# A change to a kernel

A Trainium2 kernel in raw Bass. Each change is traced through the code before it is run; then its result is given, and at the end why.

## The inputs

From the reference program:

~~~python
kernel_name = 'mk_gnn_preln_d2_gnn_r8_3218f6'
~~~

The reference program's inputs, by name, type and shape:

~~~text
x: float32 [2500, 512]
src: int32 [40000]
dst: int32 [40000]
L0_gnn_weight: float32 [512, 512]
L0_gnn_bias: float32 [512]
L1_gnn_Wq: float32 [2, 512, 512]
L1_gnn_bq: float32 [2, 512]
L1_gnn_Wk: float32 [2, 512, 512]
L1_gnn_Wv: float32 [2, 512, 512]
L1_gnn_Wo: float32 [2, 512, 512]
L1_gnn_bo: float32 [2, 512]
L1_gnn_W1: float32 [2, 256, 512]
L1_gnn_b1: float32 [2, 256]
L1_gnn_W2: float32 [2, 512, 256]
L1_gnn_b2: float32 [2, 512]
L1_gnn_g1: float32 [2, 512]
L1_gnn_beta1: float32 [2, 512]
L1_gnn_g2: float32 [2, 512]
L1_gnn_beta2: float32 [2, 512]
L1_gnn_ln_g: float32 [512]
L1_gnn_ln_b: float32 [512]
~~~

## The kernel

This version passes the check below. Parts that the changes do not touch are left out, as marked.

~~~python
from contextlib import ExitStack
import concourse.bass as bass
from concourse import mybir
F32 = mybir.dt.float32
F16 = mybir.dt.float16
BF16 = mybir.dt.bfloat16
I32 = mybir.dt.int32
U32 = mybir.dt.uint32
U16 = mybir.dt.uint16
ALU = mybir.AluOpType
ACT = mybir.ActivationFunctionType
AXX = mybir.AxisListType.X
N = 2500
E = 40000
D = 512
H = 8
DH = D // H
# ... lines 18 to 20 left out
SCALING = float(DH) ** -0.5
P = 125
NT = N // P
FC = D // 128
HC = FF // 128
BANK = 512
EP = 125
NCOL = E // EP
GC = 2
NG = NCOL // GC
GE = GC * EP
# ... lines 32 to 48 stand in the diff
NCH = N // CH
KC = 500
SB = 3
TB = 3
HEAD0 = 6
NKC = N // KC
BPC = KC // P
UNITS = NT * H
LAG = 3
PROBS = 3
BY_DMA = (0, 2, 4)
BY_PE = tuple(k for k in range(NKC) if k not in BY_DMA)
HIGH_BY = {0: "POOL", 2: "POOL", 4: "ACT"}
LOW_BY = {0: "POOL", 2: "POOL", 4: "POOL"}
PB = 2
STAGES = 3
ACROSS = 4
# ... lines 66 to 74 left out
def apart(engine, waits_met):
    engine.sem_inc(waits_met, 1)
CUTS = ((0, 112), (112, 125))
BOTH = 16 * len(CUTS)
def load_rows(engine, tile, rows, landed):
    for p0, p1 in CUTS:
        engine.dma_start(tile[p0:p1], rows[p0:p1]).then_inc(landed, 16)
# ... lines 82 to 85 left out
    def __init__(self, engine, semaphore, base=0):
        self.engine, self.semaphore, self.base, self.n = engine, semaphore, base, 0
    def done(self, instruction):
        instruction.then_inc(self.semaphore, 1)
        self.n += 1
    def wait(self, but=0):
        self.engine.wait_ge(self.semaphore, self.base + self.n - but)
def gnn_kernel(nc, x, src_cols, dst_cols, src_runs, dst_runs, w0, bias0, wq, wk, wv, wo, w1, w2,
               vectors, lng, lnb, out):
    top = ExitStack()
    def sem(name):
        return top.enter_context(nc.semaphore(name))
    def dram(name, shape, dt):
        return nc.dram_tensor(name, shape, dt, kind="Internal").ap()
    def psum(ctx, name, shape, dt=F32):
        return ctx.enter_context(nc.psum_tensor(name, shape, dt))
    def sb(ctx, name, shape, dt=F32):
        return ctx.enter_context(nc.sbuf_tensor(name, shape, dt))
    counts = dram("counts", [TABLE, 1], U16)
# ... lines 105 to 112 left out
    with top:
        identity = sb(top, "identity", [128, 128])
        eps_col = sb(top, "eps_col", [128, 1])
        consts_ready = sem("consts_ready")
        dve_steps = sem("dve_steps")
        waits_met = sem("waits_met")
        xt = sb(top, "xt", [128, FC, N])
        vec = sb(top, "vec", [128, 30])
        keys = sb(top, "keys", [128, H, N], F16)
        values = sb(top, "values", [P, H, NT, 2 * DH], F16)
        first_heads, last_heads, straight = sem("first_heads"), sem("last_heads"), sem("straight")
        front(nc, sem, psum, sb, locals())
        transformer(nc, sem, psum, sb, locals())
def front(nc, sem, psum, sb, g):
    x, w0, bias0, xt = g["x"], g["w0"], g["bias0"], g["xt"]
    src_cols, dst_cols, src_runs, dst_runs = g["src_cols"], g["dst_cols"], g["src_runs"], g["dst_runs"]
    counts, bias_rows, x1_rows = g["counts"], g["bias_rows"], g["x1_rows"]
    pair_flat, deg_flat = g["pair_flat"], g["deg_flat"]
    identity, eps_col, consts_ready = g["identity"], g["eps_col"], g["consts_ready"]
    vec, q_tiles, k_heads, v_heads = g["vec"], g["q_tiles"], g["k_heads"], g["v_heads"]
    keys, values = g["keys"], g["values"]
    first_heads, last_heads, straight = g["first_heads"], g["last_heads"], g["straight"]
    XR = 4
    STAGED = NT - 1
    APART = 17
    dve_steps, waits_met = g["dve_steps"], g["waits_met"]
# ... lines 139 to 149 stand in the diff
        hw_rooms = (keys[0:P, H // 2:H, :].rearrange("p h n -> p (h n)")[:, 0:2 * 9 * D].bitcast(F32),
                    values[:, H // 2:H, :, :].rearrange("p h t e -> p (h t e)").bitcast(F32))
        hw_tiles = [room.rearrange("p (t d) -> p t d", d=D)[:, t, :] for room, n in zip(hw_rooms, (9, 10)) for t in range(n)]
        hw_tiles.append(sb(ctx, "hw_last", [P, D])[:, :])
        def hw(t):
            return hw_tiles[t]
        norm = sb(ctx, "norm", [P, NT])
        cell = sb(ctx, "cell", [EP, NCOL], U32)
        count = sb(ctx, "count", [EP, NCOL], U16)
        needed_i = sb(ctx, "needed_i", [1, NT], I32)
# ... lines 160 to 166 stand in the diff
        x1_rstd = sb(ctx, "x1_rstd", [P, 1])
# ... lines 168 to 201 stand in the diff
            deg_root = sb(first, "deg_root", [P, NT])
            stats = sb(first, "stats", [P, NT, 6])
            mv = sb(first, "mv", [P, NT, 2])
            root = sb(first, "root", [P, NT])
            rstd = sb(first, "rstd", [P, NT])
            shift = sb(first, "shift", [P, NT])
        with ExitStack() as second:
            bias = [sb(second, f"edge_bias{b}", [P, N]) for b in range(2)]
            xr = [sb(second, f"x_ring{r}", [P, D]) for r in range(XR)]
            weights = dict(wq=g["wq"], wk=g["wk"], wv=g["wv"])
            projection_weights(sb, second, weights)
            bq8 = sb(second, "bq8", [128, FC])
            qf = sb(second, "qf", [128, FC, P])
            q_both = [sb(second, f"q_both{b}", [128, FC, 2, P], F16) for b in range(2)]
            k_hi = [sb(second, f"k_hi{b}", [128, FC, P], F16) for b in range(2)]
            k_lo = [sb(second, f"k_lo{b}", [128, FC, P], F16) for b in range(2)]
# ... lines 218 to 224 stand in the diff
        turn_ps = [psum(ctx, f"turn_ps{b}", [128, BANK]) for b in range(2)]
        agg_ps = [psum(ctx, f"agg_ps{b}", [128, BANK]) for b in range(2)]
        x1_ps = psum(ctx, "x1_ps", [128, BANK])
        edges_loaded = sem("edges_loaded")
# ... lines 229 to 235 stand in the diff
        zeroed = sem("zeroed")
        ramps_ready = sem("ramps_ready")
        rows_loaded = [sem("rows_loaded0"), sem("rows_loaded1")]
# ... lines 239 to 241 left out
        cells_ready = sem("cells_ready")
        onehots_ready = sem("onehots_ready")
        onehots_used = sem("onehots_used")
        deg_ready = sem("deg_ready")
        deg_stored = sem("deg_stored")
        deg_loaded = sem("deg_loaded")
        needed_ready = sem("needed_ready")
        needed_turned = sem("needed_turned")
        variances_ready = sem("variances_ready")
        roots_ready = sem("roots_ready")
        scales_ready = sem("scales_ready")
        norm_ready = sem("norm_ready")
        h_ready = sem("h_ready")
        h_turned = sem("h_turned")
        ht_ready = sem("ht_ready")
        hw_summed = sem("hw_summed")
        hw_ready = sem("hw_ready")
        first_done = sem("first_done")
# ... lines 260 to 272 left out
        weights_loaded = sem("weights0_loaded")
# ... lines 274 to 276 left out
        q_high, k_high, v_high = sem("q0_high"), sem("k0_high"), sem("v0_high")
        q_low, k_low, v_low = sem("q0_low"), sem("k0_low"), sem("v0_low")
        qkv_stored = [sem("qkv0_stored0"), sem("qkv0_stored1")]
        QKV = 6 * 16 + BOTH
        x1_var = sem("x1_var")
        x1_rooted = sem("x1_rooted")
        x1_scaled = sem("x1_scaled")
# ... lines 284 to 289 stand in the diff
                load_rows(sp, dst_run_i[:, :], dst_runs, runs_loaded)
                load_rows(sp, src_run_i[:, :], src_runs, runs_loaded)
                load_rows(sp, dst_i[:, :], dst_cols, edges_loaded)
                load_rows(sp, src_i[:, :], src_cols, edges_loaded)
# ... lines 294 to 308 stand in the diff
                    sp.wait_ge(bias_ready, NKC * (t + 1))
                    store_rows(sp, bias_rows[t * P:(t + 1) * P, :], bias[t % 2][:, :], bias_stored[t % 2])
                def store_x1(t):
                    sp.wait_ge(x1_ready, t + 1)
                    store_rows(sp, x1_rows[:, t * D:(t + 1) * D], xr[t % XR][:, :], x1_stored[t % XR])
                def store_q(t):
                    b = t % 2
                    sp.wait_ge(q_low, t + 1)
                    for odd in range(2):
                        sp.dma_start(q_tiles[t * DH:(t + 1) * DH, :].rearrange("d (c o x) -> d o c x", o=2, c=FC)[:, odd, :, :],
                                     q_both[b][64 * odd:64 * odd + 64, :, :, :].rearrange("p c s n -> p c (s n)")
                                     ).then_inc(qkv_stored[b], 16)
                def store_k(t):
                    b = t % 2
                    sp.wait_ge(k_low, t + 1)
                    for part, tile in ((0, k_hi[b]), (1, k_lo[b])):
                        for odd in range(2):
                            rows_of = k_heads[:, t * P:(t + 1) * P].rearrange("(c o s d) n -> o s d c n", c=FC, o=2, s=2)
                            sp.dma_start(rows_of[odd, part, :, :, :], tile[64 * odd:64 * odd + 64, :, :]).then_inc(qkv_stored[b], 16)
                def store_v(t):
                    sp.wait_ge(v_low, t + 1)
                    store_rows(sp, v_heads[:, t * 2 * DH:(t + 1) * 2 * DH].rearrange("(h p) e -> p h e", h=H), v_both[t % 2][:, :, :],
                               qkv_stored[t % 2])
                def keys_back(heads, landed):
                    for h in heads:
                        sp.dma_start(keys[:, h, 0:STAGED * P], k_heads[h * 128:(h + 1) * 128, 0:STAGED * P]).then_inc(landed, 16)
# ... lines 335 to 347 left out
                def load_parts(t):
                    last_group = sp.value_load(needed_i[0:1, t:t + 1], min_val=1, max_val=NG)
# ... lines 350 to 352 left out
                    for side in range(SIDES):
                        at = slice(side * N, (side + 1) * N)
                        load_rows(sp, parts[t % 2][:, at], counts_rows[t * P:(t + 1) * P, at], parts_loaded[t % 2])
# ... lines 356 to 365 stand in the diff
                    if t >= 3:
                        store_q(t - 3)
                        store_k(t - 3)
                    store_x1(t - 2)
                    if t >= 3:
                        store_v(t - 3)
# ... lines 372 to 378 left out
                for t in range(APART, NT):
# ... lines 380 to 385 left out
                    store_q(t - 2)
                    store_k(t - 2)
                    store_v(t - 2)
# ... lines 389 to 394 stand in the diff
                for b in range(2):
                    sp.wait_ge(qkv_stored[b], QKV * len(range(b, STAGED, 2)))
                keys_back(range(2), first_heads)
# ... lines 398 to 409 left out
                for b in range(2):
                    sp.wait_ge(bias_stored[b], BOTH * NT // 2)
                sp.wait_ge(qkv_stored[(NT - 1) % 2], QKV * (STAGED // 2) + 32)
                for r in range(XR):
                    sp.wait_ge(x1_stored[r], BOTH * NT // XR)
                sp.wait_ge(straight, 4 * 16 + BOTH)
            @block.gpsimd
            def _(pool):
                pool.memset(identity[:, :], 0.0).then_inc(consts_ready, 1)
                pool.memset(eps_col[:, :], EPS).then_inc(consts_ready, 1)
                pool.wait_ge(consts_ready, 2)
                pool.affine_select(out=identity[:, :], in_=identity[:, :], compare_op=ALU.not_equal, fill=1.0,
# ... lines 422 to 441 stand in the diff
                    for c in range(q * GC, (q + 1) * GC):
                        pool.indirect_dma_start(counts, bass.IndirectOffsetOnAxis(cell[:, c:c + 1], 0),
                                                count[:, c:c + 1], None, compute_op=ALU.add).then_inc(group_writes[n], 16)
                for n in range(SIDES):
                    pool.wait_ge(group_writes[n], 16 * GC * NG // SIDES)
                    pool.sem_inc(groups_landed, 1)
            @block.vector
            def _(dve):
# ... lines 450 to 455 stand in the diff
                        own = slice((c // GC) * GE, (c // GC + 1) * GE)
                        after = GE - EP - (c % GC) * EP
# ... lines 458 to 475 stand in the diff
                                         ALU.mult, ALU.add).then_inc(pairs_ready, 1)
                dve.wait_ge(edges_loaded, 2 * BOTH)
# ... lines 478 to 544 stand in the diff
                    steps.wait()
                    steps.done(dve.scalar_tensor_tensor(xr[r][:, :], conv[:, :], 0.0, xr[r][:, :], ALU.max, ALU.add))
                    steps.wait()
                    dve.sem_inc(x1_ready, 1)
                    steps.done(dve.bn_stats(x1_stats[:, :], xr[r][:, :]))
                    steps.wait()
# ... lines 551 to 555 left out
                    steps.wait()
                    dve.scalar_tensor_tensor(x1_shift[:, :], x1_mv[:, 0:1], -1.0, x1_rstd[:, :], ALU.mult, ALU.mult
                                             ).then_inc(x1_scaled, 1)
                def low_q(t):
                    b = t % 2
                    dve.wait_ge(q_high, t + 1)
                    dve.tensor_tensor(q_both[b][:, :, 1, :], qf[:, :, :], q_both[b][:, :, 0, :], ALU.subtract).then_inc(q_low, 1)
# ... lines 563 to 567 left out
                def low_v(t):
                    b = t % 2
                    dve.wait_ge(v_high, t + 1)
                    dve.tensor_tensor(v_both[b][:, :, DH:2 * DH], v_ps[:, :].rearrange("p (h d) -> p h d", h=H),
                                      v_both[b][:, :, 0:DH], ALU.subtract).then_inc(v_low, 1)
                def piece(k):
                    return slice(k * KC, (k + 1) * KC)
                def merge(t):
                    b = t % 2
                    dve.wait_ge(parts_loaded[b], SIDES * BOTH * (t // 2 + 1))
                    if t >= 2:
                        dve.wait_ge(bias_ready, NKC * (t - 1))
                    for k in range(NKC):
                        dve.tensor_tensor(cnt[b][:, piece(k)], parts[b][:, piece(k)], parts[b][:, N + k * KC:N + (k + 1) * KC],
                                          ALU.add).then_inc(merged, 1)
                def least(t):
                    b = t % 2
                    dve.wait_ge(merged, NKC * (t + 1))
                    if t >= 2:
                        dve.wait_ge(bias_stored[b], BOTH * (t // 2))
                    for k in range(NKC):
                        dve.tensor_scalar(bias[b][:, piece(k)], cnt[b][:, piece(k)], 1.0, None, ALU.max).then_inc(least_ready, 1)
                def mask(t):
                    b = t % 2
                    dve.wait_ge(log_ready, 2 * (t + 1))
                    for k in range(NKC):
# ... lines 594 to 599 stand in the diff
                    least(t)
                    if t >= 1:
                        low_q(t - 1)
# ... lines 603 to 615 left out
                    low_q(t)
                    low_k(t)
                    low_v(t)
# ... lines 619 to 632 stand in the diff
                act.dma_start(deg_col[:, :], deg_flat[0:N, :].rearrange("(t p) o -> p (t o)", p=P),
# ... lines 634 to 653 stand in the diff
                    if u >= 2:
                        act.wait_ge(cnt_t_used, u - 1)
                    act.copy(turned_sb[u % 2][0:P, :], turn_ps[u % 2][0:P, 0:KC]).then_inc(cnt_t_ready, 1)
                def logarithm(t):
                    act.wait_ge(least_ready, NKC * (t + 1))
                    act.activation(bias[t % 2][:, :], bias[t % 2][:, :], ACT.Ln).then_inc(log_ready, 1)
                def absent(t):
                    act.wait_ge(cnt_turned, NKC * (t + 1))
                    act.wait_ge(least_ready, NKC * (t + 1))
                    act.activation(cnt[t % 2][:, :], cnt[t % 2][:, :], ACT.Relu, bias=1.0, scale=-1.0).then_inc(log_ready, 1)
                def normalise(t):
                    act.wait_ge(x1_var, t + 1)
                    act.activation(x1_root[:, :], x1_mv[:, 1:2], ACT.Sqrt, bias=eps_col[0:P, :]).then_inc(x1_rooted, 1)
                    act.wait_ge(x1_scaled, t + 1)
                    act.activation(h[t % 2][:, :], xr[t % XR][:, :], ACT.Relu,
                                   bias=x1_shift[:, :], scale=x1_rstd[:, :]).then_inc(x1_h, 1)
                def keep_turned(t):
                    if t == 0:
                        act.wait_ge(zeroed, 16 * ZDMAS)
                    act.wait_ge(x1_turned, t + 1)
                    act.copy(xt[:, :, t * P:(t + 1) * P],
                             x1_ps[:, 0:FC * P].rearrange("p (c n) -> p c n", c=FC)).then_inc(xt_ready, 1)
                def high_q(t):
# ... lines 677 to 680 left out
                    for o in range(FC):
                        act.activation(qf[:, o, :], q_ps[:, o * P:(o + 1) * P], ACT.Identity,
                                       bias=bq8[:, o:o + 1], scale=SCALING).then_inc(q_scaled, 1)
# ... lines 684 to 730 left out
            def _(pe):
                for q in range(QP):
                    pe.wait_ge(onehots_ready, 2 * (q + 1))
                    for c in range(QC):
                        mm = pe.matmul(deg_ps[:, :], lhsT=onehot_hi[q % 2][:, c, :], rhs=onehot_lo[q % 2][:, c, :],
# ... lines 736 to 761 stand in the diff
                    pe.wait_ge(merged, u + 1)
                    if u >= 2:
                        pe.wait_ge(cnt_t_ready, u - 1)
                    for j in range(BPC):
                        at = (k * BPC + j) * P
                        mm = pe.transpose(turn_ps[u % 2][0:P, j * P:(j + 1) * P], cnt[t % 2][:, at:at + P], identity[0:P, 0:P])
                    mm.then_inc(cnt_turned, 1)
                def add(t, k):
# ... lines 770 to 773 left out
                    for j in range(BPC):
                        s = k * BPC + j
                        mm = pe.matmul(agg_ps[t % 2][0:P, :], lhsT=turned_sb[u % 2][0:P, j * P:(j + 1) * P],
                                       rhs=hw(s), start=(s == 0), stop=(s == NT - 1))
                    mm.then_inc(cnt_t_used, 1)
                def turn_x1(t):
                    pe.wait_ge(x1_h, t + 1)
                    for c in range(FC):
                        mm = pe.transpose(x1_ps[:, c * P:(c + 1) * P], h[t % 2][:, c * 128:(c + 1) * 128], identity[0:P, 0:P])
                    mm.then_inc(x1_turned, 1)
                def project(t, name, ps, summed, read, count):
# ... lines 785 to 789 left out
                    for o in range(FC):
                        for k in range(FC):
                            mm = pe.matmul(ps[:, o * P:(o + 1) * P], lhsT=weights[name][:, k, o * 128:(o + 1) * 128],
# ... lines 793 to 841 left out
        weights = ctx.enter_context(ExitStack())
# ... lines 843 to 861 left out
def load_weights(engine, g, layer, qkv_weights):
    for name in ("wq", "wk", "wv"):
        engine.dma_start(g[name + "_sb"][:, :, :].rearrange("p c d -> p (c d)"), g[name][layer * 128:(layer + 1) * 128, :]
                         ).then_inc(qkv_weights, 16)
def projections(nc, sem, psum, sb, g, layer):
    xt, keys, values, vec, q_tiles = g["xt"], g["keys"], g["values"], g["vec"], g["q_tiles"]
    wq_sb, wk_sb, wv_sb = g["wq_sb"], g["wk_sb"], g["wv_sb"]
    gain, shift = g["last_gain"], g["last_shift"]
    VB = 2
# ... lines 871 to 989 left out
    xt, keys, values, vec, q_tiles = g["xt"], g["keys"], g["values"], g["vec"], g["q_tiles"]
    bias_rows, identity, stats = g["bias_rows"], g["identity"], g["stats"]
# ... lines 992 to 996 left out
        bias = [sb(ctx, f"mask{b}", [P, N]) for b in range(2)]
# ... lines 998 to 1356 left out
    xt, vec, eps_col, stats = g["xt"], g["vec"], g["eps_col"], g["stats"]
    AHEAD = 2
# ... lines 1359 to 1361 left out
        mv = sb(ctx, "bn_mv", [128, FC, 2])
        root = sb(ctx, "bn_root", [128, FC])
# ... lines 1364 to 1499 left out
def final_norm(nc, sem, psum, sb, g):
    xt, x1, lng_sb, identity, eps_col, out = g["xt"], g["x1_back"], g["lng_sb"], g["identity"], g["eps_col"], g["out"]
    gain, shift = g["last_gain"], g["last_shift"]
    GROUP, BANKS, ROWS = 4, 8, 6
    with ExitStack() as ctx:
        rows = [sb(ctx, f"ln_rows{r}", [P, D]) for r in range(ROWS)]
        stats = sb(ctx, "ln_stats", [P, NT, 6])
        mv = sb(ctx, "ln_mv", [P, NT, 2])
        root = sb(ctx, "ln_root", [P, NT])
        rstd = sb(ctx, "ln_rstd", [P, NT])
        turn_ps = [psum(ctx, f"ln_turn{r}", [P, BANK]) for r in range(BANKS)]
# ... lines 1511 to 1594 left out
    def columns(v):
        layers, f = v.shape
        return v.reshape(layers, f // 128, 128).transpose(0, 2, 1).reshape(layers * 128, f // 128)
# ... lines 1598 to 1620 left out
~~~

## The check

Each version is built for the chip and then run in the instruction-level simulator with its race detector on. The run must end, and the outputs must be finite and agree with the reference within bounds. A version can fail by a data race, a semaphore race, a deadlock, NaN or inf, wrong values, a read of memory that it has not written, or a refusal by the build. The simulator fills memory that was never written with NaN and refuses most reads of bytes that still belong to an earlier tile. The race detector takes semaphore waits and drains, with what follows from them, as order. Queue order serves between TensorE's matmuls and transposes, except in the row-tile case below; on another engine it does not order a compute instruction's write after an earlier compute instruction's read, whatever the distance. It also counts as data races, when nothing orders them, two engines on one PSUM bank and 32-partition quadrant, reads included; two matmuls from different row tiles of one tiling mode into one bank and quadrant; and two Pool instructions in which different Q7 cores both read or both write the same 16 partitions, the cores being counted from each operand's start partition. A wait on an engine's compute instruction covers its earlier compute instructions. Most reads of SBUF or PSUM bytes last written under another tensor's name are refused, padding included.

## Change 1, to the kernel above

~~~diff
--- before.py
+++ after.py
@@ -32,17 +32,17 @@
 PER_ROW = 4
 NB = NG // PER_ROW
 BC = PER_ROW * GC
-LATER = 4096.0
-EARLY = 2
-AHEAD = 5
+LATER = 1024.0
 SIDES = 2
 ROW = SIDES * N
-SAVED = 4
+SPARE = SIDES * GE
 ZCOLS = 12216
 ZREP = 2
 ZDMAS = 8
-TABLE = 128 * ZCOLS * ZDMAS
-assert TABLE >= N * ROW + SIDES * GE
+ZCELLS = 128 * ZCOLS
+TABLE = ZCELLS * ZDMAS
+assert TABLE >= SPARE + N * ROW
+GATED = 6
 MASKED = -1.0e30
 FLOOR = -1.0e20
 CH = 250
@@ -139,11 +139,15 @@
     HI, LO = 40, 64
     QP = 8
     QC = NCOL // QP
-    HALVES = 2
-    TH = NT // HALVES
-    counts_rows = counts[0:N * ROW, :].rearrange("(n m) o -> n (m o)", m=ROW)
-    counts_flat = counts.rearrange("(p a) o -> p (a o)", p=128)
-    zeros = xt[:, :, :].rearrange("p c n -> p (c n)")[:, 0:ZCOLS // ZREP // 2]
+    LC = -(-NCOL // 128)
+    NEEDED = LC * 128
+    XPARTS = 2
+    XT = NT // XPARTS
+    LEAST_AT, NEEDED_AT = 4, 9
+    counts_rows = counts[SPARE:SPARE + N * ROW, :].rearrange("(n m) o -> n (m o)", m=ROW)
+    xt_flat = xt[:, :, :].rearrange("p c n -> p (c n)")
+    zeros = xt_flat[:, 0:ZCOLS // ZREP // 2]
+    w0_sb = xt_flat[:, ZCOLS // ZREP // 2:ZCOLS // ZREP // 2 + FC * D].rearrange("p (c d) -> p c d", c=FC)
     with ExitStack() as ctx:
         parts = [keys[0:P, 2 * b:2 * b + 2, :].rearrange("p h n -> p (h n)").bitcast(U16)[:, 0:ROW] for b in range(2)]
         cnt = [values[:, 2 * b:2 * b + 2, :, :].rearrange("p h t e -> p (h t e)").bitcast(F32)[:, 0:N] for b in range(2)]
@@ -160,7 +164,6 @@
         h = [sb(ctx, f"h{b}", [P, D]) for b in range(2)]
         turned_sb = [sb(ctx, f"turned{b}", [128, KC]) for b in range(2)]
         bias0_sb = sb(ctx, "bias0_sb", [P, D])
-        conv = sb(ctx, "conv", [P, D])
         x1_stats = sb(ctx, "x1_stats", [P, 6])
         x1_mv = sb(ctx, "x1_mv", [P, 2])
         x1_root = sb(ctx, "x1_root", [P, 1])
@@ -168,34 +171,42 @@
         x1_shift = sb(ctx, "x1_shift", [P, 1])
         with ExitStack() as first:
             x_sb = sb(first, "x_sb", [P, NT, D])
-            room = keys[:, 0:H // 2, :].rearrange("p h n -> p (h n)")
-            w0_sb = room[:, 0:2 * FC * D].bitcast(F32).rearrange("p (c d) -> p c d", c=FC)
-            room = room[0:EP, 2 * FC * D:].bitcast(BF16)
+            room = keys[0:EP, 0:H // 2, :].rearrange("p h n -> p (h n)").bitcast(BF16)
             onehot_lo = [room[:, b * QC * LO:(b + 1) * QC * LO].rearrange("p (c w) -> p c w", w=LO) for b in range(2)]
             room = values[:, 0:H // 2, :, :].rearrange("p h t e -> p (h t e)").bitcast(BF16)
             onehot_hi = [room[:, b * QC * HI:(b + 1) * QC * HI].rearrange("p (c w) -> p c w", w=HI) for b in range(2)]
-            below = room[:, 2 * QC * HI:2 * QC * HI + TH * NCOL].rearrange("p (t c) -> p t c", t=TH)
-            earlier = sb(first, "earlier", [EP, 2 * GE - EP])
             src_i = sb(first, "src_i", [EP, NCOL], I32)
             dst_i = sb(first, "dst_i", [EP, NCOL], I32)
             digit_i = sb(first, "digit_i", [EP, 2, NCOL], I32)
             digit = sb(first, "digit", [EP, 2, NCOL], BF16)
             ramp_i = sb(first, "ramp_i", [EP, LO], I32)
             ramp = sb(first, "ramp", [EP, LO], BF16)
-            pair = sb(first, "pair", [EP, NCOL])
             spare_i = sb(first, "spare_i", [EP, NCOL], I32)
             side_i = sb(first, "side_i", [EP, NCOL], I32)
-            home = sb(first, "home", [EP, NCOL])
-            to_spare = sb(first, "to_spare", [EP, NCOL])
             group_i = sb(first, "group_i", [EP, NCOL], I32)
             src_run_i = sb(first, "src_run_i", [EP, NCOL], I32)
             dst_run_i = sb(first, "dst_run_i", [EP, NCOL], I32)
             pair_run = sb(first, "pair_run", [EP, NCOL])
+            block_i = sb(first, "block_i", [1, ZDMAS], I32)
+            block_start = sb(first, "block_start", [1, ZDMAS])
+            step16 = sb(first, "step16", [1, ZDMAS])
+            most = sb(first, "most", [1, 1])
+            reached_blocks = sb(first, "reached_blocks", [1, ZDMAS])
+            zeros_due = sb(first, "zeros_due", [1, GATED])
+            zeros_due_i = sb(first, "zeros_due_i", [1, GATED], I32)
+            pair = sb(first, "pair", [EP, NCOL])
+            home = sb(first, "home", [EP, NCOL])
+            to_spare = sb(first, "to_spare", [EP, NCOL])
+            earlier = sb(first, "earlier", [EP, 2 * GE - EP], BF16)
             pair_row = [sb(first, f"pair_row{b}", [EP, PER_ROW * GE]) for b in range(2)]
             matches = [sb(first, f"matches{r}", [EP, GE], BF16) for r in range(2)]
-            tally = sb(first, "tally", [EP, NCOL])
+            tally = [sb(first, f"tally{b}", [EP, BC]) for b in range(2)]
             moved = sb(first, "moved", [EP, BC])
-            needed = sb(first, "needed", [EP, NT])
+            dst_f = sb(first, "dst_f", [EP, NCOL])
+            least_col = sb(first, "least_col", [128, LC])
+            tile_end_i = sb(first, "tile_end_i", [NT, 1], I32)
+            tile_end = sb(first, "tile_end", [NT, 1])
+            below = sb(first, "below", [NT, NCOL])
             needed_col = sb(first, "needed_col", [NT, 1])
             deg_sb = sb(first, "deg_sb", [HI, LO])
             deg_col = sb(first, "deg_col", [P, NT])
@@ -218,7 +229,8 @@
             v_both = [sb(second, f"v_both{b}", [P, H, 2 * DH], F16) for b in range(2)]
         with ExitStack() as first:
             deg_ps = psum(first, "deg_ps", [HI, LO])
-            needed_ps = psum(first, "needed_ps", [NT, 2 * 128])
+            needed_ps = psum(first, "needed_ps", [128, BANK])
+            least_ps = psum(first, "least_ps", [NT, BANK])
         q_ps = psum(ctx, "q_ps", [128, BANK])
         k_ps = psum(ctx, "k_ps", [128, BANK])
         v_ps = psum(ctx, "v_ps", [P, BANK])
@@ -229,7 +241,7 @@
         runs_loaded = sem("runs_loaded")
         pairs_ready = sem("pairs_ready")
         pairs_stored = sem("pairs_stored")
-        x_loaded = sem("x_loaded")
+        x_loaded = [sem(f"x_loaded{q}") for q in range(XPARTS)]
         w0_loaded = sem("w0_loaded")
         bias0_loaded = sem("bias0_loaded")
         zeros_ready = sem("zeros_ready")
@@ -284,6 +296,9 @@
         x1_h = sem("x1_h")
         x1_turned = sem("x1_turned")
         xt_ready = sem("xt_ready")
+        zero_rows = zeros.bitcast(U16).unsqueeze(1).broadcast_to([128, ZREP, ZCOLS // ZREP])
+        def zero_block(k):
+            return counts[k * ZCELLS:(k + 1) * ZCELLS, :].rearrange("(p r c) o -> p r (c o)", p=128, r=ZREP)
         with nc.Block() as block:
             @block.sync
             def _(sp):
@@ -294,15 +309,20 @@
                 sp.wait_ge(pairs_ready, 1)
                 store_rows(sp, pair_flat.rearrange("o (p c) -> (o p) c", p=EP), pair_run[:, :], pairs_stored)
                 sp.wait_ge(pairs_stored, BOTH)
-                for k in range(NB):
+                def load_pairs(k):
                     if k >= 2:
                         sp.wait_ge(rows_used, k - 1)
                     at = slice(k * PER_ROW * GE, (k + 1) * PER_ROW * GE)
                     load_rows(sp, pair_row[k % 2][:, :], pair_flat[:, at].broadcast_to([EP, PER_ROW * GE]), rows_loaded[k % 2])
+                load_pairs(0)
+                for k in range(1, ZDMAS):
+                    load_pairs(k)
+                    sp.wait_ge(zeroed, 16 * k)
+                    sp.dma_start(zero_block(k), zero_rows).then_inc(zeroed, 16)
                 sp.dma_start(bias0_sb[:, :], bias0.broadcast_to([P, D])).then_inc(bias0_loaded, 16)
                 sp.dma_start(vec[:, :], g["vectors"][0:128, :]).then_inc(vec_loaded, 16)
-                sp.wait_ge(needed_ready, 3)
-                sp.wait_ge(first_done, 1)
+                for k in range(ZDMAS, NB):
+                    load_pairs(k)
                 def load_x(t):
                     load_rows(sp, xr[t % XR][:, :], x[t * P:(t + 1) * P, :], x_back[t % XR])
                 def store_bias(t):
@@ -356,10 +376,14 @@
                 def room_for_x(t):
                     sp.wait_ge(x1_stored[t % XR], BOTH * (t // XR))
                     sp.wait_ge(x1_h, t - XR + 1)
+                sp.wait_ge(onehots_used, QP)
+                sp.wait_ge(needed_ready, 4)
+                sp.wait_ge(zeroed, 16 * ZDMAS)
                 load_parts(0)
-                load_weights(sp, weights, 0, weights_loaded)
+                sp.wait_ge(first_done, 1)
                 for t in range(XR - 1):
                     load_x(t)
+                load_weights(sp, weights, 0, weights_loaded)
                 load_parts(1)
                 for t in range(2, APART):
                     store_bias(t - 2)
@@ -389,6 +413,9 @@
                     store_bias(t - 1)
                     store_x1(t - 1)
                     load_parts(t)
+                store_q(NT - 2)
+                store_k(NT - 2)
+                store_v(NT - 2)
                 store_q(NT - 2)
                 store_k(NT - 2)
                 store_v(NT - 2)
@@ -422,20 +449,29 @@
                                    base=0, pattern=[[-1, 128]], channel_multiplier=1).then_inc(consts_ready, 1)
                 pool.iota(spare_i[:, :], pattern=[[0, NG // SIDES], [GE, SIDES], [EP, GC]], base=0,
                           channel_multiplier=1).then_inc(ramps_ready, 1)
-                pool.memset(earlier[:, :], 1.0 + LATER).then_inc(ramps_ready, 1)
+                pool.memset(earlier[:, :], LATER).then_inc(ramps_ready, 1)
                 pool.wait_ge(ramps_ready, 2)
                 pool.affine_select(out=earlier[:, :], in_=earlier[:, :], compare_op=ALU.is_gt, fill=1.0,
                                    base=GE - EP, pattern=[[-1, 2 * GE - EP]], channel_multiplier=1
                                    ).then_inc(ramps_ready, 1)
                 pool.iota(ramp_i[:, :], pattern=[[1, LO]], base=0, channel_multiplier=0).then_inc(ramps_ready, 1)
-                pool.iota(side_i[:, :], pattern=[[0, NG // SIDES], [N, SIDES], [0, GC]], base=0,
+                pool.iota(side_i[:, :], pattern=[[0, NG // SIDES], [N, SIDES], [0, GC]], base=SPARE,
                           channel_multiplier=0).then_inc(ramps_ready, 1)
+                pool.iota(block_i[:, :], pattern=[[1, ZDMAS]], base=0, channel_multiplier=0).then_inc(ramps_ready, 1)
+                pool.memset(step16[:, :], 16.0).then_inc(ramps_ready, 1)
+                pool.iota(tile_end_i[:, :], pattern=[[0, 1]], base=P, channel_multiplier=P).then_inc(ramps_ready, 1)
                 pool.iota(group_i[:, :], pattern=[[1, NG], [0, GC]], base=1, channel_multiplier=0).then_inc(ramps_ready, 1)
-                pool.wait_ge(zeroed, 16 * ZDMAS)
                 for q in range(NG):
                     n, turn = q % SIDES, q // SIDES
                     if q % PER_ROW == 0:
-                        pool.wait_ge(cells_ready, q // PER_ROW + 1)
+                        k = q // PER_ROW
+                        pool.wait_ge(cells_ready, k + 1)
+                        if k < GATED:
+                            blocks = pool.value_load(zeros_due_i[0:1, k:k + 1], min_val=16, max_val=16 * ZDMAS)
+                            pool.wait_ge(zeroed, blocks)
+                            apart(pool, waits_met)
+                        elif k == GATED:
+                            pool.wait_ge(zeroed, 16 * ZDMAS)
                     if turn > 0:
                         pool.wait_ge(group_writes[n], 16 * GC * turn)
                         pool.sem_inc(groups_landed, 1)
@@ -450,6 +486,9 @@
                 steps = Steps(dve, dve_steps)
                 def tallies(k):
                     dve.wait_ge(rows_loaded[k % 2], BOTH * (k // 2 + 1))
+                    here = tally[k % 2]
+                    if k < GATED:
+                        steps.done(dve.tensor_reduce(most[:, :], pair_row[k % 2][0:1, :], AXX, ALU.max))
                     for c in range(BC):
                         if c >= 2:
                             steps.wait(but=1)
@@ -458,18 +497,50 @@
                         at = k * BC + c
                         steps.done(dve.scalar_tensor_tensor(
                             matches[c % 2][:, :], pair_row[k % 2][:, own], pair[:, at:at + 1],
-                            earlier[:, after:after + GE], ALU.is_equal, ALU.mult, accum_out=tally[:, at:at + 1]))
+                            earlier[:, after:after + GE], ALU.is_equal, ALU.mult, accum_out=here[:, c:c + 1]))
                     steps.wait()
                     dve.sem_inc(rows_used, 1)
                     at = slice(k * BC, (k + 1) * BC)
-                    steps.done(dve.scalar_tensor_tensor(moved[:, :], tally[:, at], LATER - 0.5, to_spare[:, at],
+                    steps.done(dve.scalar_tensor_tensor(moved[:, :], here[:, :], LATER - 0.5, to_spare[:, at],
                                                         ALU.is_gt, ALU.mult))
-                    steps.done(dve.scalar_tensor_tensor(count[:, at], tally[:, at], LATER - 0.5, tally[:, at],
+                    steps.done(dve.scalar_tensor_tensor(count[:, at], here[:, :], LATER - 0.5, here[:, :],
                                                         ALU.is_lt, ALU.mult))
-                    steps.wait(but=1)
+                    if k < GATED:
+                        steps.done(dve.scalar_tensor_tensor(
+                            reached_blocks[:, :], block_start[:, :], most[:, :], step16[:, :],
+                            ALU.is_le, ALU.mult, accum_out=zeros_due[:, k:k + 1]))
+                        steps.wait()
+                        steps.done(dve.tensor_copy(zeros_due_i[:, k:k + 1], zeros_due[:, k:k + 1]))
+                    else:
+                        steps.wait(but=1)
                     steps.done(dve.tensor_tensor(cell[:, at], moved[:, :], home[:, at], ALU.add))
                     steps.wait()
                     dve.sem_inc(cells_ready, 1)
+                def onehots(q):
+                    if q >= 2:
+                        dve.wait_ge(onehots_used, q - 1)
+                    for d, (hot, width) in enumerate(((onehot_hi, HI), (onehot_lo, LO))):
+                        dve.tensor_tensor(hot[q % 2][:, :, :],
+                                          digit[:, d, q * QC:(q + 1) * QC].unsqueeze(2).broadcast_to([EP, QC, width]),
+                                          ramp[:, 0:width].unsqueeze(1).broadcast_to([EP, QC, width]),
+                                          ALU.is_equal).then_inc(onehots_ready, 1)
+                def least_nodes():
+                    dve.wait_ge(needed_turned, 1)
+                    full = NCOL // 128
+                    steps.done(dve.tensor_reduce(least_col[:, 0:full], needed_ps[:, 0:full * 128].rearrange(
+                        "p (j e) -> p j e", e=128)[:, :, 0:EP], AXX, ALU.min))
+                    steps.done(dve.tensor_reduce(least_col[0:NCOL % 128, full:full + 1],
+                                                 needed_ps[0:NCOL % 128, full * 128:full * 128 + EP], AXX, ALU.min))
+                    steps.wait()
+                    dve.sem_inc(needed_ready, 1)
+                def last_groups():
+                    dve.wait_ge(needed_turned, 2)
+                    steps.done(dve.scalar_tensor_tensor(below[:, :], least_ps[:, 0:NCOL], tile_end[:, :],
+                                                        group_i[0:NT, :], ALU.is_lt, ALU.mult))
+                    steps.wait()
+                    steps.done(dve.tensor_reduce(needed_col[:, :], below[:, :], AXX, ALU.max))
+                    steps.wait()
+                    dve.sem_inc(needed_ready, 1)
                 dve.memset(zeros, 0.0).then_inc(zeros_ready, 1)
                 dve.wait_ge(runs_loaded, 2 * BOTH)
                 dve.scalar_tensor_tensor(pair_run[:, :], dst_run_i[:, :], float(N), src_run_i[:, :],
@@ -478,67 +549,64 @@
                 steps.done(dve.scalar_tensor_tensor(pair[:, :], dst_i[:, :], float(N), src_i[:, :], ALU.mult, ALU.add))
                 steps.done(dve.tensor_scalar(digit_i[:, 0, :], dst_i[:, :], 6, None, ALU.logical_shift_right))
                 steps.done(dve.tensor_scalar(digit_i[:, 1, :], dst_i[:, :], LO - 1, None, ALU.bitwise_and))
-                dve.wait_ge(ramps_ready, 6)
+                dve.wait_ge(ramps_ready, 9)
                 steps.wait()
                 steps.done(dve.scalar_tensor_tensor(home[:, :], dst_i[:, :], float(N), pair[:, :], ALU.mult, ALU.add))
                 steps.done(dve.tensor_copy(ramp[:, :], ramp_i[:, :]))
+                steps.done(dve.tensor_scalar(block_start[:, :], block_i[:, :], ZCELLS / 2, -(SPARE + N) / 2, ALU.mult, ALU.add))
                 steps.wait()
                 steps.done(dve.tensor_tensor(home[:, :], home[:, :], side_i[:, :], ALU.add))
                 steps.wait()
                 steps.done(dve.tensor_copy(digit[:, :, :], digit_i[:, :, :]))
-                steps.done(dve.scalar_tensor_tensor(to_spare[:, :], spare_i[:, :], float(N * ROW), home[:, :], ALU.add, ALU.subtract))
+                steps.done(dve.tensor_copy(dst_f[:, :], dst_i[:, :]))
+                steps.done(dve.tensor_copy(tile_end[:, :], tile_end_i[:, :]))
+                steps.done(dve.scalar_tensor_tensor(to_spare[:, :], spare_i[:, :], 0.0, home[:, :], ALU.add, ALU.subtract))
                 steps.wait()
-                for q in range(QP):
-                    if q >= 2:
-                        dve.wait_ge(onehots_used, q - 1)
-                    for d, (hot, width) in enumerate(((onehot_hi, HI), (onehot_lo, LO))):
-                        dve.tensor_tensor(hot[q % 2][:, :, :],
-                                          digit[:, d, q * QC:(q + 1) * QC].unsqueeze(2).broadcast_to([EP, QC, width]),
-                                          ramp[:, 0:width].unsqueeze(1).broadcast_to([EP, QC, width]),
-                                          ALU.is_equal).then_inc(onehots_ready, 1)
-                for k in range(EARLY):
-                    tallies(k)
-                for half in range(HALVES):
-                    for t in range(TH):
-                        steps.done(dve.scalar_tensor_tensor(below[:, t, :], dst_i[:, :], float(P * (half * TH + t + 1)),
-                                                            group_i[:, :], ALU.is_lt, ALU.mult))
-                    steps.wait()
-                    steps.done(dve.tensor_reduce(needed[:, half * TH:(half + 1) * TH], below[:, :, :], AXX, ALU.max))
-                    steps.wait()
                 dve.sem_inc(needed_ready, 1)
-                for k in range(EARLY, AHEAD):
-                    tallies(k)
-                dve.wait_ge(x_loaded, BOTH)
+                onehots(0)
+                onehots(1)
+                tallies(0)
+                for q in range(2, 5):
+                    onehots(q)
+                tallies(1)
+                for q in range(5, QP):
+                    onehots(q)
+                tallies(2)
+                dve.wait_ge(onehots_used, QP)
+                dve.tensor_scalar(deg_sb[:, :], deg_ps[:, :], 1.0, None, ALU.max).then_inc(deg_ready, 1)
                 for t in range(NT):
+                    if t % XT == 0:
+                        dve.wait_ge(x_loaded[t // XT], BOTH)
                     steps.done(dve.bn_stats(stats[:, t, :], x_sb[:, t, :]))
                 steps.wait()
                 for t in range(NT):
                     ins = dve.bn_aggr(mv[:, t, :], stats[:, t, :])
                 ins.then_inc(variances_ready, 1)
-                dve.wait_ge(needed_turned, 1)
-                steps.done(dve.tensor_reduce(needed_col[:, :], needed_ps[:, 0:EP], AXX, ALU.max))
-                steps.wait()
-                dve.sem_inc(needed_ready, 1)
-                dve.wait_ge(needed_turned, 2)
-                dve.tensor_scalar(needed_i[:, :], needed_ps[0:1, 128:128 + NT], 1.0, None, ALU.max
-                                  ).then_inc(needed_ready, 1)
-                dve.wait_ge(roots_ready, 1)
+                tallies(3)
+                dve.wait_ge(roots_ready, 2)
                 steps.done(dve.reciprocal(rstd[:, :], root[:, :]))
                 steps.wait()
                 dve.scalar_tensor_tensor(shift[:, :], mv[:, :, 0], -1.0, rstd[:, :], ALU.mult, ALU.mult).then_inc(scales_ready, 1)
-                dve.wait_ge(onehots_used, QP)
-                dve.tensor_scalar(deg_sb[:, :], deg_ps[:, :], 1.0, None, ALU.max).then_inc(deg_ready, 1)
-                dve.wait_ge(roots_ready, 2)
                 dve.reciprocal(norm[:, :], deg_root[:, :]).then_inc(norm_ready, 1)
-                for k in range(AHEAD, NB):
+                tallies(4)
+                tallies(5)
+                least_nodes()
+                for k in range(6, 10):
                     tallies(k)
-                dve.wait_ge(hw_ready, NT)
-                dve.wait_ge(zeroed, 16 * ZDMAS)
-                dve.sem_inc(first_done, 1)
-                dve.wait_ge(bias0_loaded, 16)
+                last_groups()
+                for k in range(10, 14):
+                    tallies(k)
+                dve.wait_ge(needed_turned, 3)
+                dve.tensor_scalar(needed_i[:, :], needed_ps[0:1, NEEDED:NEEDED + NT], 1.0, None, ALU.max
+                                  ).then_inc(needed_ready, 1)
+                for k in range(14, NB):
+                    tallies(k)
                 def convolve(t):
                     r = t % XR
                     dve.wait_ge(cnt_t_used, NKC * (t + 1))
+                    if t >= 2:
+                        dve.wait_ge(x1_turned, t - 1)
+                    conv = h[t % 2]
                     steps.done(dve.scalar_tensor_tensor(conv[:, :], agg_ps[t % 2][0:P, :], norm[:, t:t + 1], bias0_sb[:, :],
                                                         ALU.mult, ALU.add))
                     dve.wait_ge(x_back[r], BOTH * (t // XR + 1))
@@ -594,6 +662,9 @@
                         dve.scalar_tensor_tensor(bias[b][:, piece(k)], cnt[b][:, piece(k)], MASKED, bias[b][:, piece(k)],
                                                  ALU.mult, ALU.add).then_inc(bias_ready, 1)
                 merge(0)
+                dve.wait_ge(hw_ready, NT)
+                dve.sem_inc(first_done, 1)
+                dve.wait_ge(bias0_loaded, 16)
                 for t in range(APART):
                     if t >= 2:
                         low_v(t - 2)
@@ -619,14 +690,12 @@
             @block.scalar
             def _(act):
                 act.wait_ge(zeros_ready, 1)
-                for k in range(ZDMAS):
-                    act.dma_start(counts_flat[:, k * ZCOLS:(k + 1) * ZCOLS].rearrange("p (r c) -> p r c", r=ZREP),
-                                  zeros.bitcast(U16).unsqueeze(1).broadcast_to([128, ZREP, ZCOLS // ZREP])).then_inc(zeroed, 16)
-                load_rows(act, x_sb[:, :, :], x.rearrange("(t p) d -> p t d", p=P), x_loaded)
-                act.dma_start(w0_sb[:, :, :], w0.rearrange("(c p) d -> p c d", p=128)).then_inc(w0_loaded, 16)
-                act.wait_ge(consts_ready, 3)
-                act.wait_ge(variances_ready, 1)
-                act.activation(root[:, :], mv[:, :, 1], ACT.Sqrt, bias=eps_col[0:P, :]).then_inc(roots_ready, 1)
+                act.dma_start(zero_block(0), zero_rows).then_inc(zeroed, 16)
+                x_tiles = x.rearrange("(t p) d -> p t d", p=P)
+                for q in range(XPARTS):
+                    tiles = slice(q * XT, (q + 1) * XT)
+                    load_rows(act, x_sb[:, tiles, :], x_tiles[:, tiles, :], x_loaded[q])
+                act.dma_start(w0_sb, w0.rearrange("(c p) d -> p c d", p=128)).then_inc(w0_loaded, 16)
                 act.wait_ge(deg_ready, 1)
                 act.dma_start(deg_flat.rearrange("(a b) o -> a (b o)", b=LO), deg_sb[:, :]).then_inc(deg_stored, 16)
                 act.wait_ge(deg_stored, 16)
@@ -634,20 +703,33 @@
                               allow_slow_non_contiguous=True).then_inc(deg_loaded, 16)
                 act.wait_ge(deg_loaded, 16)
                 act.activation(deg_root[:, :], deg_col[:, :], ACT.Sqrt).then_inc(roots_ready, 1)
+                act.wait_ge(consts_ready, 3)
+                act.wait_ge(variances_ready, 1)
+                act.activation(root[:, :], mv[:, :, 1], ACT.Sqrt, bias=eps_col[0:P, :]).then_inc(roots_ready, 1)
                 act.wait_ge(scales_ready, 1)
-                act.wait_ge(norm_ready, 1)
-                for t in range(NT):
-                    b = t % 2
+                def nodes_h(t):
                     if t >= 2:
                         act.wait_ge(h_turned, t - 1)
-                    act.activation(h[b][:, :], x_sb[:, t, :], ACT.Relu,
+                    act.activation(h[t % 2][:, :], x_sb[:, t, :], ACT.Relu,
                                    bias=shift[:, t:t + 1], scale=rstd[:, t:t + 1]).then_inc(h_ready, 1)
+                def turned_h(t):
                     act.wait_ge(h_turned, t + 1)
                     if t >= 2:
                         act.wait_ge(hw_summed, t - 1)
-                    act.copy(turned_sb[b][:, :], turn_ps[b][:, 0:FC * P]).then_inc(ht_ready, 1)
+                    act.copy(turned_sb[t % 2][:, :], turn_ps[t % 2][:, 0:FC * P]).then_inc(ht_ready, 1)
+                def scaled_hw(t):
                     act.wait_ge(hw_summed, t + 1)
-                    act.activation(hw(t), agg_ps[b][0:P, :], ACT.Copy, scale=norm[:, t:t + 1]).then_inc(hw_ready, 1)
+                    act.activation(hw(t), agg_ps[t % 2][0:P, :], ACT.Copy, scale=norm[:, t:t + 1]).then_inc(hw_ready, 1)
+                nodes_h(0)
+                nodes_h(1)
+                turned_h(0)
+                act.wait_ge(norm_ready, 1)
+                for t in range(NT):
+                    if t + 1 < NT:
+                        turned_h(t + 1)
+                    if t + 2 < NT:
+                        nodes_h(t + 2)
+                    scaled_hw(t)
                 def chunk(t, k):
                     u = NKC * t + k
                     act.wait_ge(cnt_turned, u + 1)
@@ -736,26 +818,46 @@
                                        start=(q == 0 and c == 0), stop=(q == QP - 1 and c == QC - 1))
                     mm.then_inc(onehots_used, 1)
                 pe.wait_ge(consts_ready, 3)
-                pe.wait_ge(needed_ready, 1)
-                pe.transpose(needed_ps[:, 0:EP], needed[:, :], identity[0:EP, 0:EP]).then_inc(needed_turned, 1)
-                pe.wait_ge(needed_ready, 2)
-                pe.transpose(needed_ps[0:1, 128:128 + NT], needed_col[:, :], identity[0:NT, 0:NT]).then_inc(needed_turned, 1)
-                pe.wait_ge(w0_loaded, 16)
-                for t in range(NT):
-                    b = t % 2
+                def turn_h(t):
                     pe.wait_ge(h_ready, t + 1)
                     if t >= 2:
                         pe.wait_ge(ht_ready, t - 1)
                     for c in range(FC):
-                        mm = pe.transpose(turn_ps[b][:, c * P:(c + 1) * P], h[b][:, c * 128:(c + 1) * 128], identity[0:P, 0:P])
+                        mm = pe.transpose(turn_ps[t % 2][:, c * P:(c + 1) * P], h[t % 2][:, c * 128:(c + 1) * 128],
+                                          identity[0:P, 0:P])
                     mm.then_inc(h_turned, 1)
+                def times_w0(t):
                     pe.wait_ge(ht_ready, t + 1)
                     if t >= 2:
                         pe.wait_ge(hw_ready, t - 1)
                     for c in range(FC):
-                        mm = pe.matmul(agg_ps[b][0:P, :], lhsT=turned_sb[b][:, c * P:(c + 1) * P], rhs=w0_sb[:, c, :],
+                        mm = pe.matmul(agg_ps[t % 2][0:P, :], lhsT=turned_sb[t % 2][:, c * P:(c + 1) * P], rhs=w0_sb[:, c, :],
                                        start=(c == 0), stop=(c == FC - 1))
                     mm.then_inc(hw_summed, 1)
+                def columns(j):
+                    return slice(j * 128, min((j + 1) * 128, NCOL))
+                pe.wait_ge(needed_ready, 1)
+                for j in range(LC):
+                    mm = pe.transpose(needed_ps[0:min(128, NCOL - j * 128), j * 128:j * 128 + EP], dst_f[:, columns(j)],
+                                      identity[0:EP, 0:EP])
+                mm.then_inc(needed_turned, 1)
+                turn_h(0)
+                pe.wait_ge(w0_loaded, 16)
+                for t in range(NT):
+                    if t + 1 < NT:
+                        turn_h(t + 1)
+                    times_w0(t)
+                    if t == LEAST_AT:
+                        pe.wait_ge(needed_ready, 2)
+                        for j in range(LC):
+                            rows = min(128, NCOL - j * 128)
+                            mm = pe.matmul(least_ps[:, columns(j)], lhsT=least_col[0:rows, j:j + 1].broadcast_to([rows, NT]),
+                                           rhs=identity[0:rows, 0:rows], start=True, stop=True)
+                        mm.then_inc(needed_turned, 1)
+                    if t == NEEDED_AT:
+                        pe.wait_ge(needed_ready, 3)
+                        pe.transpose(needed_ps[0:1, NEEDED:NEEDED + NT], needed_col[:, :], identity[0:NT, 0:NT]
+                                     ).then_inc(needed_turned, 1)
                 pe.wait_ge(hw_ready, NT)
                 def turn(t, k):
                     u = NKC * t + k
~~~

### Trace

1. The diff, hunk by hunk.
 - Constants: `LATER` 1024, `SPARE` = 500 at the head of `counts`, `ZCELLS`, `GATED` = 6.
 - Views: `counts_rows` shifted by `SPARE`; `w0_sb` moves into `xt_flat`.
 - Tiles: `conv` is removed; new block, tally, dst_f, least_col, tile_end and below tiles; `earlier` becomes BF16.
 - PSUM: `needed_ps` and `least_ps`, one bank each.
 - `x_loaded` becomes a list; `zero_block(k)` is added.
 - SP: zero DMAs alternate with `load_pairs`; the waits before `load_parts(0)` move.
 - SP tail: `store_q(NT - 2)`, `store_k(NT - 2)`, `store_v(NT - 2)` are added ahead of the same three lines.
 - Pool: new iotas, register wait on `zeroed`.
 - DVE: tallies with `zeros_due`, `least_nodes`, `last_groups`, reordered front, `conv = h[t % 2]`, `first_done` after `merge(0)`.
 - ACT: one zero DMA, x in two parts, pipelined h.
 - PE: pipelined `turn_h`/`times_w0`, minimum matmuls at t = 4, last transpose at t = 9.

2. Zero blocks. ZCELLS = 128 * 12216 = 1563648, eight blocks give 12509184, against 500 + 2500 * 5000 = 12500500. It fits. A cell is 500 + 5000*dst + 2500*side + src, at most 2*pair + 3000. `block_start` = k*781824 - 1500, so `block_start <= most` covers every block that cell can reach. Block 0 always counts, so the minimum of 16 holds and the spare cells at the head are covered. `sp.wait_ge(zeroed, 16 * k)` before block k makes each threshold name exact DMAs.

3. Deadlock between SP and DVE? `load_pairs(7)` waits `rows_used` 6, so `tallies(5)`. That comes after `roots_ready` 2, which ACT gives after `deg_ready` and `variances_ready`. `deg_ready` needs `onehots_used` 8, from onehots that DVE issues before it. x comes from the ACT queue. No cycle is found. `least_nodes` waits for `needed_turned` 1, which PE issues after `needed_ready` 1, sent before the onehots. `last_groups` needs the t = 4 matmuls, which need `needed_ready` 2 from `least_nodes`. The last transpose needs 3. The increments run 1, 2, 3, 4 in order.

4. Is every ramp finished at `ramps_ready` 9? Pool gives spare, earlier, select, ramp, side, block, step16, tile_end and group: nine.

5. PSUM. `least_ps` gets column ranges 0:128, 128:256, 256:320 with `start=True` each. The zero region's bits are cleared, not the data, as the Trainium skill's PSUM page states, and nothing accumulates later. K is 128, 128, 64, matching `identity[0:rows, 0:rows]`. The late transpose into `needed_ps[0:1, 384:404]` follows `needed_ready` 3, after the DVE reads of that bank. DVE reads it after `needed_turned` 3.

6. Exactness of the tallies. 1024 and 1 are exact in bf16, and at most 250 positions of 1 stay below 1023.5. `here` is rewritten two batches later, after `steps.wait()`; `most` is also read before a wait that closes its batch.

7. Borrowed memory. `w0_sb` covers words 3054 to 5102 of `xt`; zeros end at 3054. `keep_turned` writes `xt` only after `zeroed` 128 and after turns that follow `pe.wait_ge(hw_ready, NT)`. `conv` in `h[t % 2]` is guarded by `x1_turned` t - 1 for t >= 2, and ACT overwrites it after `x1_scaled`. `parts[0]` overlays `onehot_lo`, and SP waits `onehots_used` 8 first.

8. Does the Pool read of `zeros_due_i` precede reuse of the `first` area? `first_done` follows `merge(0)`, which only proves the groups of tile 0 landed, perhaps before batch 5's register load. The lines deciding `load_parts` waits and the weight tiles are left out, so this stays open, not counted as certain.

9. The SP tail. NT = 20, so the last loop trip t = 19 does `store_q(18)`? The loop line is `store_q(t - 2)`, giving 17 at t = 19. The first added group then stores tile 18: `store_q(18)` waits `q_low` 19 and writes `q_tiles[1152:1216, :]` with two DMAs; `store_k(18)` writes columns 2250:2375 of `k_heads` with four; `store_v(18)` writes its columns with a two-piece store. The original group follows and issues all eight again to the same DRAM bytes.

10. Is anything between the pairs of writes? The second `store_q(18)` again waits `q_low` 19, already met. `store_k` and `store_v` wait only `k_low` and `v_low`. No line waits on `qkv_stored[0]` between the groups; the first such wait is `sp.wait_ge(qkv_stored[b], QKV * len(range(b, STAGED, 2)))`, after both. Could the shared SP queue order them? The Trainium skill's DMA page says two DMAs through the same engine or queue are not ordered and only the full completion semaphore is. So each second DMA writes DRAM that an in-flight one writes. The bytes are the same, so values would not change, but the write-write conflict is unordered.

11. The counts afterwards. QKV = 6*16 + 32 = 128. For b = 0, ten tiles (0, 2, ..., 18) give 1280, and the wait asks 1280. With the extra group 1408 is possible, so 1280 can be met while one original store is outstanding: a semaphore race, and `keys_back` could read unfinished rows. For b = 1 nine tiles give 1152, unchanged. This wait stands later than the second stores.

12. Ranking. The duplicated stores are certain on every schedule. The overlapping write is issued first, at the second `store_q(18)`; the ambiguous wait follows it. The open question of step 8 would also be a data race. The forecast is a data race on `q_tiles`, with a semaphore race on `qkv_stored[0]` as the alternative if same-queue writes were taken as ordered.

Verdict before the run: it fails with a data race (chance of passing: 5 in 100).

### Result

The version failed with a data race.

~~~text
RaceCondition: Single-core race (core 0)
WRITE(q_both0) without proper synchronization with prior op READ(zeros_due_i) which is Pool_sequencer instruction #143, but this WRITE is only synchronized with Pool_sequencer instructions through #128.
Prior Instruction I-1190 :  PL TensorLoad wait:S[cells_ready]>=6 out=[R[Pool_tmp_load_zeros_due_i_1189]] in=[dt.int32@zeros_due_i_set+5:[[6, 1], [1, 1]]] 
Current Instruction I-3453 : DVE TensorTensor wait:S[q0_high]>=1 out=[dt.float16@q_both0_set+125:[[1000, 128], [250, 4], [1, 125]]] in=[dt.float32@qf_set:[[500, 128], [1, 500]], dt.float16@q_both0_set:[[1000, 128], [250, 4], [1, 125]]] op=AluOpType.subtract  update:S[q0_low]++1
~~~

## Trying a fix

Step 8 left this open: the Pool load of `zeros_due_i` column 5 is #143, while DVE's `q_both0` write follows Pool only through #128. `first_done` needs Pool's load for k = 5. Steps 10 and 11 give the second slip mended here, the repeated tile-18 stores.

~~~diff
--- before.py
+++ after.py
@@ -417,7 +417,4 @@
                 store_k(NT - 2)
                 store_v(NT - 2)
-                store_q(NT - 2)
-                store_k(NT - 2)
-                store_v(NT - 2)
                 for b in range(2):
                     sp.wait_ge(qkv_stored[b], QKV * len(range(b, STAGED, 2)))
@@ -664,4 +661,5 @@
                 merge(0)
                 dve.wait_ge(hw_ready, NT)
+                dve.wait_ge(groups_landed, (GATED - 1) * PER_ROW - SIDES + 1)
                 dve.sem_inc(first_done, 1)
                 dve.wait_ge(bias0_loaded, 16)
~~~

Pool first raises `groups_landed` at q = 2, so q = 20 gives 19, after the load for k = 5. DVE waits for 5 * 4 - 2 + 1 = 19 before `first_done` and every write to the second area. All tallies precede that wait, so Pool can reach it without a deadlock. One store group per tile restores 1280 on `qkv_stored[0]`. The remaining risk is another reuse hazard, likely in left-out lines, that the first message hid. Chance of passing: 77 in 100.

The patched version passed the check.

The pass confirms that a wait on Pool past its last load of `zeros_due_i` closes the race; the patched version was not run on a chip. It cures the fault with some order to spare: threshold 19 also waits for group 18's DMAs, which the fault does not require. A semaphore raised right after the load for k = 5 would ask less. No run tested the removal of the doubled stores alone.

## Why change 1 failed

A read must be ordered before a write that reuses its bytes, by the message and the check's rules. Before the change no such read existed: Pool's only uses of `first` were the ramp tiles it wrote, which `ramps_ready` covered, and its scatters read `cell` and `count` in `ctx`. The change made Pool load `zeros_due_i`, a tile of `first`, and the waits before DVE's write to `q_both0` did not cover the last of those loads. A chip could be harmed too: engines run independently and unsynchronized access is a hazard, by the Trainium skill's architecture page. An overwritten word would give Pool a false `zeroed` threshold.

The trace in hindsight. The outcome was reached by a wrong cause. Step 8 asked the right question, "perhaps before batch 5's register load", found the deciding lines left out and left it open; the result settles it as the fault.

Step 12 is false in "The forecast is a data race on `q_tiles`": the reported pair is `zeros_due_i` and `q_both0`, at `q0_high` >= 1, tile 0, ahead of `store_q(18)`.

The doubled stores of steps 9 to 11 recount correctly: eight DMAs, 128 increments, 1280 awaited, 1408 possible. That second fault is likely real, but no run showed it; the patched version stores tile 18 once.

To carry over. When an engine gains a new read of a tile in an area that a later phase reuses, check that the gate to that phase, or each overwriting instruction's waits, covers the engine's last such read, register loads by its sequencer included.
